# A change to a kernel

A Trainium2 kernel in raw Bass. Each change is traced through the code before it is run; then its result is given, and at the end why.

## The inputs

The reference program's inputs, by name, type and shape:

~~~text
L0_attn_hidden_states: float32 [2, 1024, 256]
L0_attn_Wqkv_w: float32 [4096, 256]
L0_attn_Wqkv_b: float32 [4096]
L0_attn_lambda_q1: float32 [128]
L0_attn_lambda_k1: float32 [128]
L0_attn_lambda_q2: float32 [128]
L0_attn_lambda_k2: float32 [128]
L0_attn_subln_w: float32 [256]
L0_attn_out_w: float32 [256, 2048]
L0_attn_out_b: float32 [256]
L0_ffn_W1: float32 [1024, 256]
L0_ffn_W2: float32 [256, 1024]
L0_ffn_W3: float32 [1024, 256]
L1_attn_Wq: float32 [256, 256]
L1_attn_bq: float32 [256]
L1_attn_Wk: float32 [256, 256]
L1_attn_bk: float32 [256]
L1_attn_Wv: float32 [256, 256]
L1_attn_bv: float32 [256]
L1_attn_Wo: float32 [256, 256]
L1_attn_bo: float32 [256]
L1_ffn_w12: float32 [8, 256, 256]
L1_ffn_w3: float32 [8, 256, 128]
L1_ffn_router_w: float32 [8, 256]
L1_ffn_expert_bias: float32 [8]
L1_ffn_sw1: float32 [1024, 256]
L1_ffn_sw2: float32 [1024, 256]
L1_ffn_sw3: float32 [256, 1024]
~~~

## The kernel

This version passes the check below. Parts that the changes do not touch are left out, as marked.

~~~python
from contextlib import ExitStack
import itertools
import numpy as np
import concourse.bass as bass
from concourse import mybir
F32 = mybir.dt.float32
F32R = mybir.dt.float32r
BF16 = mybir.dt.bfloat16
I32 = mybir.dt.int32
U32 = mybir.dt.uint32
ACT = mybir.ActivationFunctionType
ALU = mybir.AluOpType
AX = mybir.AxisListType
P = 128
B, T, HID = 2, 1024, 256
NT = T // P
KC = HID // P
HALF = 512
EPS = 1e-5
D0 = 128
GROUPS0 = 4
HEADS0 = 8
E0 = 2 * D0
LAMBDA_INIT = float(0.8 - 0.6 * np.exp(-0.3 * 1))
SCALE0 = float(D0 ** -0.5)
# ... lines 26 to 33 stand in the diff
DATA_ROW, LOW_ROW = 4, 36
PAIRS1 = HEADS1 // 2
K_PAIRS, Q_PAIRS = 4, 3
# ... lines 37 to 44 left out
MAX_ROW = 0
# ... lines 46 to 66 left out
def program(nc, d, ctx):
    def sem(name):
        return ctx.enter_context(nc.semaphore(name))
    def sb(name, shape, dt=F32, scope=ctx):
        return scope.enter_context(nc.sbuf_tensor(name, shape, dt))
    ps = [ctx.enter_context(nc.psum_tensor(f"ps{i}", [P, 2 * HALF], F32)) for i in range(4)]
# ... lines 73 to 75 left out
    X = sb("X", [P, NT, ROW])
    XT_h = sb("XT_h", [P, KC, T], F32R)
    XT_l = sb("XT_l", [P, KC, T], F32R)
    ident_r = sb("ident_r", [P, P], F32R)
    ident = ident_r[:].bitcast(F32)
# ... lines 81 to 84 left out
    eps_col = sb("eps_col", [P, 1])
# ... lines 86 to 88 left out
    neglam = sb("neglam", [P, 1])
    Wa_raw = sb("Wa_raw", [P, KC, PROJ0])
# ... lines 91 to 93 left out
    bva = sb("bva", [P, E0])
    st = sb("st", [P, NT, 6])
    mv = sb("mv", [P, NT, 2])
    sd = sb("sd", [P, NT])
    rstd = sb("rstd", [P, NT])
# ... lines 99 to 105 stand in the diff
        with ExitStack() as r:
            Xn = sb("Xn", [P, NT, HID], F32, r)
        Q_h = sb("Q_h", [P, 2, 2, T], F32R, s)
# ... lines 109 to 115 stand in the diff
        nmax = sb("nmax", [P, 4, 2], F32, s)
        lsum = sb("lsum", [P, 4, 2], F32, s)
# ... lines 118 to 124 stand in the diff
        Wo_l = sb("Wo_l", [P, 4, HID], F32R, s)
        with ExitStack() as r:
            ramp = sb("ramp", [P, HEADS1 * T // P], F32, r)
            ramp_hl = sb("ramp_hl", [P, 2, HEADS1 * T // P], F32R, r)
# ... lines 129 to 136 left out
        w2a, w2b = O[:, :, 2, :], O[:, :, 3, :]
        On = [sb(f"On{i}", [P, 2, E0], F32, s) for i in range(2)]
# ... lines 139 to 152 left out
        both = sb("both", [P, NT, EXPERTS], BF16, r)
# ... lines 154 to 223 left out
    wo_in = sem("wo_in")
# ... lines 225 to 245 left out
    wa_lo = sem("wa_lo")
# ... lines 247 to 251 left out
    s_ready = [sem("s_ready0"), sem("s_ready1")]
    nmax_ready = [sem("nmax_ready0"), sem("nmax_ready1")]
# ... lines 254 to 259 stand in the diff
    pt_lo = sem("pt_lo")
    pv_done = sem("pv_done")
    o_done = sem("o_done")
    sq_done = sem("sq_done")
# ... lines 264 to 270 stand in the diff
    ot_ps = sem("ot_ps")
    ot_hi = sem("ot_hi")
    ot_lo = sem("ot_lo")
# ... lines 274 to 359 left out
    def tile(i, n=P):
        return slice(i * n, (i + 1) * n)
# ... lines 362 to 366 left out
    def out_bank(t, alone):
        return ring[0] if alone and t % 2 else ps[3][:, HALF:]
    ORDER_LAST = (0, 1, 2, 3, 5, 7, 6, 4)
    def q_tile(n, last):
        return ORDER_LAST[n - NT] if last and n >= NT else n % NT
    def root_cols(a, half):
        return a.rearrange("p (h t) -> p h t", h=2)[:, :, tile(half, NT // 2)]
    def v_bank(t):
        return ps[3 - t % 2][:, HALF:HALF + E0]
# ... lines 376 to 388 stand in the diff
        return [("t", i) for i in (t + late,) if i < NT] + [("y", t - 1 + late)]
    def bank1(i):
        return ps[i // 2][:, tile(i % 2, HALF)]
# ... lines 392 to 428 left out
        kind, n = A_PIECES[j][0], int(A_PIECES[j][1])
# ... lines 430 to 440 left out
        kind, i, n = name[0], int(name[1]), int(name[2:] or 0)
# ... lines 442 to 455 left out
        for n, kb, a, z in piece:
# ... lines 457 to 491 left out
    def _(sp):
        def load_wa(g):
            sp.dma_start(Wa_raw[:], d["wa"][g]).then_inc(wa_in, 16)
# ... lines 495 to 497 left out
        def load_key_rows(b, p, cols, done):
            half, slot = p // 4, p % K_PAIRS
            for h in (2 * p, 2 * p + 1):
                at, heads = h % 2 * SLOT1, slice(h % 8 * D1, h % 8 * D1 + D1)
                for row, src in ((at + DATA_ROW, QK_h), (at + DATA_ROW + D1, QK_h), (at + LOW_ROW, QK_l)):
                    sp.dma_start(KS[row:row + D1, slot, cols].bitcast(F32),
                                 src[heads, 2 * half + 1, cols].bitcast(F32)).then_inc(done, 16)
# ... lines 505 to 525 left out
        def load_query_rows(b, p, cols, done):
            half, slot = p // 4, p % Q_PAIRS
            for h in (2 * p, 2 * p + 1):
                at, heads = h % 2 * SLOT1, slice(h % 8 * D1, h % 8 * D1 + D1)
                for row, src in ((at + DATA_ROW, QK_h), (at + DATA_ROW + D1, QK_l), (at + LOW_ROW, QK_h)):
                    sp.dma_start(QS[row:row + D1, 2 * slot + h % 2, cols].bitcast(F32),
                                   src[heads, 2 * half, cols].bitcast(F32)).then_inc(done, 16)
# ... lines 533 to 536 left out
        def load_queries(b, p):
            if p >= Q_PAIRS:
                sp.wait_ge(t_ready, TURNED1 * (PAIRS1 * b + p - Q_PAIRS + 1))
                sp.nop(nofuse=True)
            load_query_ones(p, qs_in[p % Q_PAIRS])
            if p == 4:
                sp.wait_ge(u_lo, 8 * b + 8)
                sp.nop(nofuse=True)
            load_query_rows(b, p, slice(0, T), qs_in[p % Q_PAIRS])
# ... lines 546 to 551 left out
                load_x_half(b, h)
        def load_x_half(b, h):
# ... lines 554 to 560 stand in the diff
                t = slice(q * (NT // STORES), (q + 1) * (NT // STORES))
                sp.dma_start(d["out"][b].rearrange("(t p) n -> p t n", p=P)[:, t], X[:, t, 0:HID]).then_inc(out_done, 16)
        def group_loads(b, g):
# ... lines 564 to 571 stand in the diff
        load_x_half(0, 1)
        sp.dma_start(Wa_raw[:, :, K_COLS], d["wa"][0][:, :, K_COLS]).then_inc(wk_in, 16)
        sp.dma_start(Wa_raw[:, :, 2 * D0:], d["wa"][0][:, :, 2 * D0:]).then_inc(wa_in, 16)
# ... lines 575 to 581 left out
        sp.dma_start(ramp[:], d["ramp"].rearrange("h (c n) -> (h c) n", n=HEADS1 * T // P)).then_inc(ramp_in, 16)
        sp.dma_start(d["krows"][0:2], d["ones"]).then_inc(rows_out, 16)
        sp.dma_start(d["qrows"], d["qconst"]).then_inc(rows_out, 16)
        for b in range(B):
# ... lines 586 to 592 left out
            if b == 0:
                sp.wait_ge(rows_ready, 2)
# ... lines 595 to 605 stand in the diff
            sp.wait_ge(pv_done, GROUPS0 * STEPS0 * (b + 1))
            for c in range(CH_F0):
# ... lines 608 to 624 left out
            sp.nop(nofuse=True)
# ... lines 626 to 633 left out
            for t in range(0, NT, 2):
                sp.dma_start(yg[:, t:t + 2], d["ys"][0:TOP * T].rearrange("(t p c) n -> p t (c n)", p=P, c=TOP)[:, t:t + 2]).then_inc(
# ... lines 636 to 641 left out
    def _(pe):
# ... lines 643 to 662 left out
        def project0(it, u):
            if isinstance(it, int) and it == 0:
                if u in (0, 4, UNITS0):
                    pe.wait_ge(wa_lo, 2 + (0, 4, UNITS0).index(u))
            elif u == 0:
                pe.wait_ge(wa_lo, 4 * it + 4)
# ... lines 669 to 683 left out
        def out_transpose(it, t, alone=False):
            pe.wait_ge(on_done, NT * it + t + 1)
# ... lines 686 to 691 left out
        def out_product(it, t):
            if t == 0:
                pe.wait_ge(wo_lo, it + 2)
            pe.wait_ge(ot_lo, NT * it + t + 1)
            for c in range(4):
                mm = pass3(pe, ring[t % 2 * 2 + 1][:, 0:HID], OT_h[t % 2][:, c, :], OT_l[t % 2][:, c, :], Wo_h[:, c, :],
                           Wo_l[:, c, :], c == 0, c == 3)
            mm.then_inc(y_mm, 1)
        def turn_w2(q):
# ... lines 701 to 706 left out
            nc.tensor.matmul(ps[3][:, HALF:], hada[:], Wo_h[:, n, :], start=True, stop=False)
            nc.tensor.matmul(ps[3][:, HALF:], hada[:], Wo_l[:, n, :], start=False, stop=True).then_inc(pre_pe, 1)
        def attn0_group(b, g, out, last):
            it = b * GROUPS0 + g
            def project_out(s, late):
                for kind, t in out0(s, late) if out else ():
                    if kind == "t":
                        out_transpose(it - 1, t)
# ... lines 715 to 720 stand in the diff
                if out and n == NT + NT // 2:
                    pe.wait_ge(y_added, 3 * NT * b + NT * g)
                if n == 0:
                    pe.wait_ge(pj_dve, UNITS_IT * it + UNITS0)
                for m in range(2):
                    if n >= 1:
                        pe.wait_ge(nmax_ready[m], STEPS0 * it + n)
                    for a, z in key_span(i):
                        mm = pass3(pe, ps[m][:, a:z], Q_h[:, h, m, tile(i)], Q_l[:, h, m, tile(i)],
                                   K_h[:, m, a:z], K_l[:, m, a:z], True, True)
                    mm.then_inc(s_ready[m], 1)
            def weigh_values(n):
                i = q_tile(n, last)
                if n < NT:
                    pe.wait_ge(v_lo, NT * it + n + 1)
                pe.wait_ge(pt_lo, STEPS0 * it + n + 1)
                if n >= 1:
                    pe.wait_ge(o_done, STEPS0 * it + n)
                for kb in range(i + 1):
                    mm = pass3(pe, ps[3][:, 0:E0], PT_h[n % 2][:, tile(kb)], PT_l[n % 2][:, tile(kb)], V_h[:, kb, :], V_l[:, kb, :],
                               kb == 0, kb == i)
                mm.then_inc(pv_done, 1)
            def transpose_p(n):
                if n >= 1:
                    pe.wait_ge(pt_lo, STEPS0 * it + n)
                pe.wait_ge(p_ready, STEPS0 * it + n + 1)
# ... lines 747 to 757 stand in the diff
                if s != NT:
                    scores(s)
# ... lines 760 to 767 stand in the diff
                if b == 0 and not out and s in W2_TURN:
                    turn_w2(W2_TURN.index(s))
            for kind, n in tail0(last):
                if kind == "u":
                    if n % 2 == 0 and n < 4:
                        pe.wait_ge(nmax_ready[n // 2], STEPS0 * it + STEPS0)
# ... lines 774 to 778 left out
                elif kind == "v":
                    weigh_values(n)
        def attn0_out(b):
            it = b * GROUPS0 + GROUPS0 - 1
# ... lines 783 to 962 left out
        def max_rows(b, p, half):
            G = PAIRS1 * b + p
# ... lines 965 to 976 left out
        def attn1_pair(b, p):
            G = PAIRS1 * b + p
# ... lines 979 to 998 left out
            def weigh_values(p, k):
                G = PAIRS1 * b + p
                pe.wait_ge(t_used, TURNED1 * G + max(v_needs(k)) + 1 + RING1)
                if k == 0:
                    pe.wait_ge(ots_done, G + 1)
                if k == 0 and p == 0:
                    pe.wait_ge(vb_done, NT * b + NT)
                for r, c, kb, n, q in v_group(k):
                    cut = P if kb == 2 * q + 1 else 0
                    j, off = T_AT[n, kb, q]
                    at = pt_slot(p, j) + off
                    mm = nc.tensor.matmul(bank1(6)[32 * c:32 * c + 32, n * 2 * P + cut:(n + 1) * 2 * P],
                                          Vs[:, kb, 2 * p + n, :], PT[:, at + cut:at + 2 * P], start=r == 0, stop=True,
                                          skip_group_check=True, tile_position=(0, 32 * c))
                mm.then_inc(pv1_done, 1)
            def output(G):
                pe.wait_ge(ots_done, G + 2)
                if p < PAIRS1:
                    pe.wait_ge(n_done, 4 * G + 8)
                else:
                    pe.wait_ge(o1_done, G)
                for blk in range(4):
                    mm = nc.tensor.transpose(bank1(7)[:, tile(blk)], OTs[:, tile(blk)], ident[:])
                mm.then_inc(o_ps, 1)
# ... lines 1023 to 1110 left out
    def _(act):
        def x_parts(b, k, h):
            for j in (2 * h, 2 * h + 1):
                act.wait_ge(xt_ps, LN_B // 2 * b + 4 * k + j + 1)
                nc.scalar.copy(XT_h[:, :, tile(j, 2 * P)], x_bank(k, j).rearrange("p (c n) -> p c n", c=KC)).then_inc(xt_hi, 1)
        def ln_sqrt(b, k, h):
            act.wait_ge(ln_ag, LN_B * b + NT * k + 4 * h + 4)
            nc.scalar.activation(sd[:, tile(h, 4)], mv[:, tile(h, 4), 1], ACT.Sqrt, bias=eps_col[:]).then_inc(ln_sd, 1)
        def split_wa(it, i):
            if i == 0:
                act.wait_ge(wa_in, 16 * it + 16)
                q = slice(2 * D0, UNITS0 // 2 * D0)
                nc.scalar.mul(Wa_raw[:, :, q], Wa_raw[:, :, q], SCALE0).then_inc(wa_scaled, 1)
                act.wait_ge(wa_scaled, it)
            part = (slice(None), i // 2, tile(i % 2, PROJ0 // 2))
            nc.scalar.copy(Wa_h[part], Wa_raw[part]).then_inc(wa_hi, 1)
# ... lines 1127 to 1130 left out
        def take0(it, u):
            if u < UNITS0:
                act.wait_ge(pj_mm, UNITS_IT * it + u + 1)
# ... lines 1134 to 1147 stand in the diff
        def take_w2(q):
            act.wait_ge(pre_pe, q + 1)
            nc.scalar.mul(w2a[:, tile(q, 2), :], ps[3][:, HALF:].rearrange("p (c n) -> p c n", c=2),
                          float((CH_F0 * P) ** -0.5)).then_inc(w2_ready, 1)
        def attn0_group(b, g, out, last):
            it = b * GROUPS0 + g
# ... lines 1154 to 1157 left out
            def high(n):
                w = (q_tile(n, last) + 1) * P
                act.wait_ge(pt_ps, STEPS0 * it + n + 1)
                if n >= 2:
                    act.wait_ge(pv_done, STEPS0 * it + n - 1)
                nc.scalar.copy(PT_h[n % 2][:, 0:w], ps[2][:, 0:w]).then_inc(pt_hi, 1)
            def squares(n):
                act.wait_ge(o_done, STEPS0 * it + n + 1)
                act.wait_ge(sq_done, STEPS0 * it + n + 1)
# ... lines 1167 to 1178 stand in the diff
                    nc.scalar.activation(e[:, 0:w], e[:, 0:w], ACT.Exp, scale=-1.0, bias=nmax[:, s % 4, m:m + 1],
                                         accum_out=lsum[:, s % 4, m:m + 1]).then_inc(exp_done[m], 1)
# ... lines 1181 to 1188 stand in the diff
                if s == STEPS0 - 1:
                    scale_ba(it + 1)
# ... lines 1191 to 1198 left out
            for kind, n in tail0(last):
                if kind == "u":
                    take0(it + 1, n)
                elif kind == "t":
# ... lines 1203 to 1222 stand in the diff
                out_high(it, t, True)
                if t >= NT // 2 and t % 2 == 0:
                    ffn_split(b, (t - NT // 2) // 2)
        def ffn_split(b, c):
# ... lines 1227 to 1229 left out
            nc.scalar.copy(Fw_h[c % FW_RING][:], Fw_raw[c % 2][:]).then_inc(fw_hi, 1)
        def silu(b, s):
            act.wait_ge(gate_mm, STEPS * b + s + 1)
            act.wait_ge(gu_used, STEPS * b + s + 1)
            nc.scalar.activation(silu_g[s % 2][:], ps[2 + s % 2][:, 0:HALF], ACT.Silu).then_inc(silu_done, 1)
        def hidden_high(b, s):
            act.wait_ge(down_mm, STEPS * b + s + 1)
            act.wait_ge(gu_used, STEPS * b + s + 3)
            nc.scalar.copy(H_h[s % H_RING][:], Hf[s % 2][:]).then_inc(h_hi, 1)
        def ffn(b, first, last, k):
            for s in range(first, last):
# ... lines 1241 to 1260 left out
        def split_experts(b, i):
# ... lines 1262 to 1264 left out
            for e in (2 * i, 2 * i + 1):
                nc.scalar.copy(E_h[:, e], E_raw[:, e]).then_inc(er_hi, 1)
        def routed(b):
            N = TILES * b
            for i in range(TILES + 4):
                k = i
                if k < TILES:
# ... lines 1272 to 1274 left out
                    nc.scalar.copy(xr_h[k % 2][:], xt_bank[k % 2][:, 0:HID].rearrange("p (c n) -> p c n", c=KC)).then_inc(rx_hi, 1)
                k = i - 3
                if 0 <= k < TILES:
# ... lines 1278 to 1280 left out
                    nc.scalar.copy(hr_h[k % 2][:], gated_bank(k)).then_inc(rh_hi, 1)
# ... lines 1282 to 1314 left out
        def attn1_pair(b, p):
            G = PAIRS1 * b + p
            for kind, n in slot1(p):
                if kind == "t":
# ... lines 1319 to 1322 left out
                    nc.scalar.activation(PT[:, at:at + HALF], bank1(RING1 + n % RING1), ACT.Exp,
                                         scale=SCALE1).then_inc(t_used, 1)
# ... lines 1325 to 1334 left out
        def router(b):
            act.wait_ge(lg_t, b + 1)
            nc.scalar.activation(ta[:], ps[1][:].rearrange("p (t n) -> p t n", t=NT)[:, :, 0:EXPERTS], ACT.Exp,
                                 scale=-1.0).then_inc(sig_exp, 1)
        def high_wa(cols, n, ready, scale=1.0):
# ... lines 1340 to 1347 left out
        for b in range(B):
# ... lines 1349 to 1364 left out
            for kind, n in FIRST1:
# ... lines 1366 to 1375 left out
                elif kind == "V":
                    act.wait_ge(v1_mm, NT * b + n + 1)
                    nc.scalar.copy(Vs[:, n, :, 0:D1], value1_bank(n).rearrange("p (h e) -> p h e", h=HEADS1)).then_inc(v1_done, 1)
# ... lines 1379 to 1383 left out
            nc.scalar.copy(Rw_h[:], Rw_raw[:]).then_inc(rw_hi, 1)
# ... lines 1385 to 1395 left out
    def _(dve):
# ... lines 1397 to 1413 left out
        def layernorm(b, k, h):
            n = 8 * b + 2 * k + h + 1
            dve.wait_ge(ln_sd, n)
            nc.vector.reciprocal(rstd[:, tile(h, 4)], sd[:, tile(h, 4)]).then_inc(ln_rs, 1)
            dve.wait_ge(ln_rs, n)
            for t in range(4 * h, 4 * h + 4):
                nc.vector.tensor_scalar(X[:, t, 0:HID], X[:, t, 0:HID], mv[:, t, 0:1], rstd[:, t:t + 1], ALU.subtract,
                                        ALU.mult).then_inc(ln_done, 1)
# ... lines 1422 to 1435 left out
        def take0(it, u):
            h, l = (K_h, K_l) if u < 4 else (Q_h, Q_l)
            at = (slice(None), u // 2) if u < 4 else (slice(None), (u - 4) // 4, (u - 4) // 2 % 2)
            at += (tile(u % 2, HALF),)
            dve.wait_ge(pj_hi, UNITS0 * it + u + 1)
# ... lines 1441 to 1459 stand in the diff
                                    OT_h[t % 2][:].bitcast(F32), ALU.subtract).then_inc(ot_lo, 1)
        def split_ramp():
# ... lines 1462 to 1465 left out
        def sum_w2(n):
# ... lines 1467 to 1474 left out
            nc.vector.tensor_tensor(o[:, :, n % 2], v[:, :, 0], v[:, :, 1], ALU.subtract if n % 2 else ALU.add).then_inc(pre_dve, 1)
        def low_w2(half):
            dve.wait_ge(pre_act, half + 2)
            nc.vector.tensor_tensor(Wo_l[:], w2b[:, tile(half, CH_F0 // 2)], Wo_h[:].bitcast(F32), ALU.subtract).then_inc(pre_dve, 1)
        def mask_parts(scores, negated, w):
# ... lines 1480 to 1482 left out
            added = bass.AP(zeros.tensor, zeros.offset, [list(zeros.ap[0]), [P, 2], [1, w // 2]])
            return *(a[:, 0:w].rearrange("p (c n) -> p c n", c=2) for a in (scores, negated)), added
        def attn0_group(b, g, out, last):
            it = b * GROUPS0 + g
            def project_out(s, late):
                for kind, t in out0(s, late) if out else ():
                    if kind == "t":
                        out_low(it - 1, t)
                    else:
                        dve.wait_ge(y_mm, NT * (it - 1) + t + 1)
                        nc.vector.tensor_tensor(X[:, t, 0:HID], ring[t % 2 * 2 + 1][:, 0:HID], X[:, t, 0:HID],
                                                ALU.add).then_inc(y_added, 1)
            def mix(n):
# ... lines 1496 to 1509 stand in the diff
                nc.vector.tensor_tensor(PT_l[n % 2][:, 0:w], ps[2][:, 0:w], PT_h[n % 2][:, 0:w].bitcast(F32),
                                        ALU.subtract).then_inc(pt_lo, 1)
            def output(n):
                dve.wait_ge(pv_done, STEPS0 * it + n + 1)
                nc.vector.tensor_scalar(O[:, q_tile(n, last), bass.ds(g % 2 * 2 + n // NT, 1), :],
# ... lines 1515 to 1546 stand in the diff
                        add_experts(b - 1, *{5: (0, 2), 6: (1, 0), 7: (1, 1), 13: (1, 2)}[s])
                    elif s >= 14:
# ... lines 1549 to 1556 left out
            mix(STEPS0 - 1)
            for kind, n in tail0(last):
                if kind == "u":
                    take0(it + 1, n)
                elif kind == "t":
# ... lines 1562 to 1579 stand in the diff
            def next_tile(t):
                if 1 <= t < NT - 1:
# ... lines 1582 to 1585 left out
        def gated(b, s):
            dve.wait_ge(silu_done, STEPS * b + s + 1)
            dve.wait_ge(up_mm, STEPS * b + s + 1)
            nc.vector.tensor_tensor(Hf[s % 2][:], ps[2 + s % 2][:, HALF:], silu_g[s % 2][:], ALU.mult).then_inc(gu_used, 1)
# ... lines 1590 to 1605 left out
        def take(b, h):
# ... lines 1607 to 1609 left out
            for t in range(4 * h, 4 * h + 4):
                ins = residual(b, 3, t, out_tile(t))
            ins.then_inc(y_taken, 1)
# ... lines 1613 to 1621 left out
        def add_experts(b, h, part):
# ... lines 1623 to 1627 left out
            for t in range(4 * h, 4 * h + 4) if part < TOP else ():
                if part:
                    dve.wait_ge(y_first, NT * b + t + 1)
                ins = nc.vector.scalar_tensor_tensor(out=X[:, t, 0:HID], in0=yg[:, t, part * HID:(part + 1) * HID],
                                                     scalar=share[:, part, t:t + 1], in1=X[:, t, 0:HID], op0=ALU.mult, op1=ALU.add)
                ins.then_inc(z_done if part and not shared_last else y_first, 1)
# ... lines 1634 to 1714 left out
        def row_max(G, j):
# ... lines 1716 to 1719 left out
            for n, i, a, z in parts:
# ... lines 1721 to 1723 left out
                if z == (i + 1) * P:
                    ins = nc.vector.tensor_tensor_reduce(out=masked[:, j % RING1, cols], in0=scores,
                                                         in1=causal[:, CAUSAL - (z - a):], scale=-1.0, scalar=3e38, op0=ALU.add,
                                                         op1=ALU.min, accum_out=dst)
                else:
                    ins = nc.vector.tensor_reduce(dst, scores, AX.X, ALU.max, negate=True)
                at += z - a
            ins.then_inc(a_used, 1)
        def max_cols(G, h):
# ... lines 1733 to 1737 left out
            high, low = (nmax1_cols[:, tiles, MAX_ROW + i::SLOT1] for i in range(2))
# ... lines 1739 to 1741 left out
        def attn1_pair(b, p):
            G = PAIRS1 * b + p
            def output(G, p):
                turned = bank1(7).rearrange("p (k c e) -> p k c e", k=4, c=4)
                dve.wait_ge(o_ps, G + 1)
                nc.vector.reciprocal(rsum1[:], turned[:, :, :, D1]).then_inc(rs1_done, 1)
                dve.wait_ge(rs1_done, G + 1)
                for n in range(2):
                    dst = O1[:, :, tile(2 * p + n, D1)].rearrange("p (c k) e -> p k c e", k=2)
                    blocks = tile(n, 2)
                    if n:
                        dst = dst[:, :, ::-1]
                    ins = nc.vector.tensor_tensor(dst, turned[:, blocks, :, 0:D1],
                                                  rsum1[:, blocks].unsqueeze(3).to_broadcast([P, 2, 4, D1]), ALU.mult)
                ins.then_inc(o1_done, 1)
# ... lines 1757 to 1848 left out
        def low_wa(n, cols, scale=None):
            dve.wait_ge(wa_hi, n)
            raw, high = Wa_raw[:, :, cols], Wa_h[:, :, cols].bitcast(F32)
# ... lines 1852 to 1855 left out
        def lambdas():
# ... lines 1857 to 1860 left out
            for k in range(2):
                nc.vector.tensor_tensor_reduce(out=lam_prod[:, k, :], in0=lam_in[:, 2 * k, :], in1=lam_in[:, 2 * k + 1, :],
                                               scale=1.0, scalar=0.0, op0=ALU.mult, op1=ALU.add,
# ... lines 1864 to 1872 left out
        low_wa(4, V_COLS).then_inc(wa_lo, 1)
        for b in range(B):
# ... lines 1875 to 1882 left out
            if b == 0:
                dve.wait_ge(pre_act, 1)
                nc.vector.scalar_tensor_tensor(out=neglam[:], in0=lam_exp[:, 1:2], scalar=-LAMBDA_INIT, in1=lam_exp[:, 0:1],
                                               op0=ALU.add, op1=ALU.subtract).then_inc(pre_dve, 1)
# ... lines 1887 to 1926 left out
    def _(pool):
        def low(dst, full, high):
            return nc.gpsimd.tensor_tensor(dst, full, high.bitcast(F32), ALU.subtract)
        def split_wa(it, i):
            pool.wait_ge(wa_hi, 4 * it + i + 1)
            part = (slice(None), i // 2, tile(i % 2, PROJ0 // 2))
            low(Wa_l[part], Wa_raw[part], Wa_h[part]).then_inc(wa_lo, 1)
        def scale_wo(it):
# ... lines 1935 to 1962 stand in the diff
                    scale_wo(it)
# ... lines 1964 to 1970 stand in the diff
                pool.nop(nofuse=True)
# ... lines 1972 to 1975 left out
            low(Fw_l[c % FW_RING][:], Fw_raw[c % 2][:], Fw_h[c % FW_RING][:]).then_inc(fw_lo, 1)
        def last_normalise(b, t):
            it, g = b * GROUPS0 + GROUPS0 - 1, GROUPS0 - 1
            if t in (2, NT // 2):
                pool.wait_ge(or_done, 2 * it + t // (NT // 2) + 1)
                pool.nop(nofuse=True)
            pool.wait_ge(ot_ps, NT * it + max(2, t - 1))
            pool.nop(nofuse=True)
            for h in range(2):
                root = NT + t if h else ORDER_LAST[t]
                ins = nc.gpsimd.tensor_scalar(On[t % 2][:, h, :], O[:, ORDER_LAST[t], g % 2 * 2 + h, :],
                                              orstd[:, root:root + 1], 1.0, ALU.mult, ALU.mult)
            ins.then_inc(on_done, 1)
# ... lines 1989 to 1992 left out
        def add_bias(row):
            nc.gpsimd.tensor_tensor(X[:, :, 0:HID], X[:, :, 0:HID], rows_bc[:, row, :].unsqueeze(1).to_broadcast([P, NT, HID]),
                                    ALU.add).then_inc(xb_done, 1)
# ... lines 1996 to 2005 left out
        def split_wb(it):
            pool.wait_ge(wb_hi, it + 1)
            low(Wb_l[:], Wb_raw[:], Wb_h[:]).then_inc(wb_lo, 1)
# ... lines 2009 to 2017 left out
        for b in range(B):
# ... lines 2019 to 2025 left out
            pool.wait_ge(y_added, 3 * NT * b + (GROUPS0 - 2) * NT)
# ... lines 2027 to 2031 left out
            low(Wv_l[:], Wv_raw[:], Wv_h[:]).then_inc(wv_lo, 1)
# ... lines 2033 to 2070 left out
def kernel(**inputs):
# ... lines 2072 to 2077 left out
    w, bias = a["L0_attn_Wqkv_w"], a["L0_attn_Wqkv_b"]
# ... lines 2079 to 2141 left out
~~~

## The check

Each version is built for the chip and then run in the instruction-level simulator with its race detector on. The run must end, and the outputs must be finite and agree with the reference within bounds. A version can fail by a data race, a semaphore race, a deadlock, NaN or inf, wrong values, a read of memory that it has not written, or a refusal by the build. The simulator fills memory that was never written with NaN and refuses most reads of bytes that still belong to an earlier tile.

## Change 1, to the kernel above

~~~diff
--- before.py
+++ after.py
@@ -26,8 +26,10 @@
 PROJ0 = 2 * D0 + 2 * 2 * D0 + E0
 UNITS0 = 12
 SPLIT_STEPS = (8, 9, 10, 11)
-ON_STEPS = {7: (2,), 8: (3, 4), 9: (5, 6), 10: (7,)}
+ON_STEPS = {3: (0,), 4: (1,), 7: (2,), 8: (3, 4), 9: (5, 6), 10: (7,)}
 STEPS0 = 2 * NT
+E1_RING = 3
+TURN_LAG, WEIGH_LAG = 3, 4
 CAUSAL = HALF + P
 HEADS1, D1 = 16, 16
 SLOT1 = 64
@@ -99,7 +101,7 @@
     with ExitStack() as s:
         O = sb("O", [P, NT, 4, E0], F32, s)
         ssq = sb("ssq", [P, 2 * STEPS0], F32, s)
-        orms = sb("orms", [P, 2, STEPS0], F32, s)
+        orms = sb("orms", [P, STEPS0], F32, s)
         orstd = sb("orstd", [P, STEPS0], F32, s)
         K_h = sb("K_h", [P, 2, T], F32R, s)
         K_l = sb("K_l", [P, 2, T], F32R, s)
@@ -109,7 +111,7 @@
         Q_l = sb("Q_l", [P, 2, 2, T], F32R, s)
         V_h = sb("V_h", [P, NT, E0], F32R, s)
         V_l = sb("V_l", [P, NT, E0], F32R, s)
-        E1 = [sb(f"E1_{i}", [P, T], F32, s) for i in range(2)]
+        E1 = [sb(f"E1_{i}", [P, T], F32, s) for i in range(E1_RING)]
         E2 = [sb(f"E2_{i}", [P, T], F32, s) for i in range(2)]
         PT_h = [sb(f"PT_h{i}", [P, T], F32R, s) for i in range(2)]
         PT_l = [sb(f"PT_l{i}", [P, T], F32R, s) for i in range(2)]
@@ -118,7 +120,7 @@
         rsum = sb("rsum", [P, 8, 2], F32, s)
         mixc = sb("mixc", [P, 4], F32, s)
         sq_junk = sb("sq_junk", [P, E0], BF16, s)
-        Wo_raw = sb("Wo_raw", [P, 4, HID], F32, s)
+        Wo_raw = Wa_raw[:, 0].rearrange("p (c n) -> p c n", n=HID)
         with ExitStack() as r:
             yg = sb("yg", [P, NT, TOP * HID], F32, r)
         Wo_h = sb("Wo_h", [P, 4, HID], F32R, s)
@@ -254,6 +256,7 @@
     exp_done = [sem("exp_done0"), sem("exp_done1")]
     rsum_ready = sem("rsum_ready")
     mix_ready = sem("mix_ready")
+    mix_scaled = sem("mix_scaled")
     p_ready = sem("p_ready")
     pt_ps = sem("pt_ps")
     pt_hi = sem("pt_hi")
@@ -264,7 +267,6 @@
     wo_scaled = sem("wo_scaled")
     wo_hi = sem("wo_hi")
     wo_lo = sem("wo_lo")
-    or_var = sem("or_var")
     or_act = sem("or_act")
     or_done = sem("or_done")
     on_done = sem("on_done")
@@ -376,13 +378,13 @@
     def tail0(last):
         u = [("u", i) for i in range(UNITS0)]
         if last:
-            return [("t", STEPS0 - 2), ("r", 0), ("v", STEPS0 - 3), ("n", 0), ("n", 1), ("t", STEPS0 - 1), ("o", 0),
-                    ("v", STEPS0 - 2), ("o", 1), ("v", STEPS0 - 1)]
-        return [("t", STEPS0 - 2), *u[0:2], ("v", STEPS0 - 3), *u[2:4], ("t", STEPS0 - 1), ("v", STEPS0 - 2), ("r", 0),
-                *u[4:9], ("v", STEPS0 - 1), *u[9:10], ("r", 1), *u[10:]]
+            return [("t", STEPS0 - 3), ("v", STEPS0 - 4), ("t", STEPS0 - 2), ("r", 0), ("v", STEPS0 - 3), ("n", 0), ("n", 1),
+                    ("t", STEPS0 - 1), ("o", 0), ("v", STEPS0 - 2), ("o", 1), ("v", STEPS0 - 1)]
+        return [("t", STEPS0 - 3), *u[0:2], ("v", STEPS0 - 4), *u[2:4], ("t", STEPS0 - 2), ("v", STEPS0 - 3), ("r", 0),
+                *u[4:6], ("t", STEPS0 - 1), ("v", STEPS0 - 2), *u[6:9], ("v", STEPS0 - 1), *u[9:10], ("r", 1), *u[10:]]
     def out0(s, late):
         t = 2 * (s - NT) + 1
-        if s == NT - 1:
+        if s == NT - 2:
             return [] if late else [("t", 0)]
         if not NT <= s < NT + NT // 2:
             return []
@@ -554,7 +556,14 @@
             sp.dma_start(Xn[:, tile(h, NT // 2)], d["x"][b].rearrange("(t p) n -> p t n", p=P)[:, tile(h, NT // 2)]).then_inc(x_in[h], 16)
         def next_wa(b, g):
             sp.wait_ge(wa_lo, 4 * (b * GROUPS0 + g) + 4)
+            sp.nop(nofuse=True)
+            sp.wait_ge(wo_lo, b * GROUPS0 + g + 1)
+            sp.nop(nofuse=True)
             load_wa(g + 1)
+        def load_wo(b, g):
+            sp.wait_ge(wa_lo, 4 * (b * GROUPS0 + g) + 8)
+            sp.nop(nofuse=True)
+            sp.dma_start(Wo_raw, d["wo0"][g]).then_inc(wo_in, 16)
         def store(b):
             for q in range(STORES):
                 sp.wait_ge(ln_done, LN_B * b + LN_B - NT + (q + 1) * (NT // STORES))
@@ -564,8 +573,6 @@
             it = b * GROUPS0 + g
             sp.wait_ge(pj_dve, it * UNITS_IT + UNITS_IT)
             sp.nop(nofuse=True)
-            sp.wait_ge(wo_lo, it + 1)
-            sp.dma_start(Wo_raw[:], d["wo0"][g]).then_inc(wo_in, 16)
             load_ba(g + 1)
         load_x_half(0, 0)
         sp.dma_start(ident_raw[:], d["ident"]).then_inc(ident_in, 16)
@@ -595,11 +602,14 @@
                 for i in range(2):
                     sp.dma_start(d["krows"][2 + i].rearrange("h (c n) -> (h c) n", n=HEADS1 * T // P),
                                  ramp_hl[:, i].bitcast(F32)).then_inc(rows_out, 16)
+            load_wo(b, 0)
+            if b == 0:
                 sp.wait_ge(w2_ready, 4)
                 sp.dma_start(d["w2s"].rearrange("c p n -> p c n"), w2a).then_inc(rows_out, 16)
             with sp.Fori(1, GROUPS0) as g:
                 next_wa(b, g)
                 group_loads(b, g)
+                load_wo(b, g)
             if b == 0:
                 sp.wait_ge(rows_out, 80)
             sp.dma_start(d["xs"], d["xs0"]).then_inc(xs_init, 16)
@@ -715,6 +725,8 @@
                     else:
                         if t >= 2:
                             pe.wait_ge(y_added, 3 * NT * b + NT * (g - 1) + t - 1)
+                        elif t == 0:
+                            pe.wait_ge(nmax_ready[0], STEPS0 * it + NT)
                         out_product(it - 1, t)
             def scores(n):
                 h, i = n // NT, q_tile(n, last)
@@ -747,11 +759,11 @@
                 if n == NT // 2:
                     pe.wait_ge(pj_dve, UNITS_IT * it + UNITS_IT)
                 for kb in range(q_tile(n, last) + 1):
-                    mm = nc.tensor.transpose(ps[2][:, tile(kb)], E1[n % 2][:, tile(kb)], ident[:])
+                    mm = nc.tensor.transpose(ps[2][:, tile(kb)], E1[n % E1_RING][:, tile(kb)], ident[:])
                 mm.then_inc(pt_ps, 1)
             for s in range(STEPS0):
-                if s >= 2:
-                    transpose_p(s - 2)
+                if s >= TURN_LAG:
+                    transpose_p(s - TURN_LAG)
                 if s == 0:
                     for t in v_tiles(s):
                         project0(it, UNITS0 + t)
@@ -760,8 +772,8 @@
                 for t in v_tiles(s) if s else ():
                     project0(it, UNITS0 + t)
                 project_out(s, 0)
-                if s >= 3:
-                    weigh_values(s - 3)
+                if s >= WEIGH_LAG:
+                    weigh_values(s - WEIGH_LAG)
                 if s == NT:
                     scores(s)
                 project_out(s, 1)
@@ -1134,14 +1146,24 @@
                 dst = K_h[:, u // 2, tile(u % 2, HALF)] if u < 4 else \
                     Q_h[:, (u - 4) // 4, (u - 4) // 2 % 2, tile(u % 2, HALF)]
                 nc.scalar.activation(dst, ring[u % 4], ACT.Identity, bias=ba[:, u // 2:u // 2 + 1]).then_inc(pj_hi, 1)
-        def out_root(it, half):
-            act.wait_ge(or_var, 2 * it + half + 1)
-            nc.scalar.activation(root_cols(orms[:, 1], half), root_cols(orms[:, 0], half), ACT.Sqrt).then_inc(or_act, 1)
+        def out_root(it, g, half):
+            act.wait_ge(sq_done, STEPS0 * it + (STEPS0 if half else STEPS0 - NT // 2) + 1)
+            act.nop(nofuse=True)
+            nc.scalar.activation(root_cols(orms[:], half), root_cols(ssq[:, bass.ds(g % 2 * STEPS0, STEPS0)], half), ACT.Sqrt,
+                                 scale=1.0 / E0, bias=eps_col[:]).then_inc(or_act, 1)
         def out_high(it, t, alone=False):
             if t >= 2:
                 act.wait_ge(y_mm, NT * it + t - 1)
             act.wait_ge(ot_ps, NT * it + t + 1)
             nc.scalar.copy(OT_h[t % 2][:], out_bank(t, alone).rearrange("p (c n) -> p c n", c=4)).then_inc(ot_hi, 1)
+        def out_normalise(it, g, t):
+            if t == 0:
+                act.wait_ge(or_done, 2 * it + 1)
+            for h in range(2):
+                root = h * NT + t
+                ins = nc.scalar.activation(On[t % 2][:, h:h + 1, :], O[:, t, bass.ds(g % 2 * 2 + h, 1), :], ACT.Copy,
+                                           scale=orstd[:, root:root + 1])
+            ins.then_inc(on_done, 1)
         def high_w2(half):
             act.wait_ge(pre_dve, W2_SUMMED)
             nc.scalar.copy(Wo_h[:], w2b[:, tile(half, CH_F0 // 2)]).then_inc(pre_act, 1)
@@ -1167,12 +1189,12 @@
                 nc.scalar.activation(sq_junk[:].unsqueeze(1), O[:, q_tile(n, last), bass.ds(g % 2 * 2 + n // NT, 1), :], ACT.Square,
                                      accum_out=ssq[:, bass.ds(g % 2 * STEPS0 + n, 1)]).then_inc(sq_done, 1)
             for s in range(STEPS0):
-                if s >= 2:
-                    high(s - 2)
+                if s >= TURN_LAG:
+                    high(s - TURN_LAG)
                 w = (q_tile(s, last) + 1) * P
                 if s == NT:
                     project_out(s, 0)
-                for m, e in ((0, E1[s % 2]), (1, E2[s % 2])):
+                for m, e in ((0, E1[s % E1_RING]), (1, E2[s % 2])):
                     if m == 1 and s != NT:
                         project_out(s, 0)
                     act.wait_ge(nmax_ready[m], STEPS0 * it + s + 1)
@@ -1181,8 +1203,8 @@
                 for t in v_tiles(s):
                     act.wait_ge(pj_dve, UNITS_IT * it + UNITS0 + t + 1)
                     nc.scalar.copy(V_h[:, t, :], O[:, t, bass.ds(g % 2 * 2 + 1, 1), :]).then_inc(v_hi, 1)
-                if s >= 4:
-                    squares(s - 4)
+                if s > WEIGH_LAG:
+                    squares(s - WEIGH_LAG - 1)
                 project_out(s, 1)
                 if s in SPLIT_STEPS:
                     split_wa(it + 1, SPLIT_STEPS.index(s))
@@ -1203,20 +1225,22 @@
                     high(n)
                 elif kind == "o":
                     out_high(it, n, True)
+                elif kind == "n":
+                    out_normalise(it, g, n)
                 elif kind == "r":
                     if n == 1:
                         squares(STEPS0 - 1)
-                    out_root(it, n)
+                    out_root(it, g, n)
                 elif kind == "v":
                     if n == STEPS0 - (3 if last else 2):
                         if out:
                             act.wait_ge(y_mm, NT * it)
                         act.wait_ge(wo_scaled, KC * it + KC)
-                        nc.scalar.copy(Wo_h[:], Wo_raw[:]).then_inc(wo_hi, 1)
+                        nc.scalar.copy(Wo_h[:], Wo_raw).then_inc(wo_hi, 1)
                     squares(n - 1)
             if last:
                 squares(STEPS0 - 1)
-                out_root(it, 1)
+                out_root(it, g, 1)
         def attn0_out(b):
             it = b * GROUPS0 + GROUPS0 - 1
             for t in range(2, NT):
@@ -1441,19 +1465,10 @@
             nc.vector.scalar_tensor_tensor(out=l[at], in0=ring[u % 4], scalar=ba[:, u // 2:u // 2 + 1],
                                            in1=h[at].bitcast(F32), op0=ALU.add,
                                            op1=ALU.subtract).then_inc(pj_dve, 1)
-        def out_mean(it, g, half):
-            dve.wait_ge(sq_done, STEPS0 * it + (STEPS0 if half else STEPS0 - NT // 2) + 1)
-            nc.vector.tensor_scalar(root_cols(orms[:, 0], half), root_cols(ssq[:, bass.ds(g % 2 * STEPS0, STEPS0)], half),
-                                    1.0 / E0, EPS, ALU.mult, ALU.add).then_inc(or_var, 1)
         def out_rstd(it, half):
             dve.wait_ge(or_act, 2 * it + half + 1)
-            nc.vector.reciprocal(root_cols(orstd[:], half), root_cols(orms[:, 1], half)).then_inc(or_done, 1)
+            nc.vector.reciprocal(root_cols(orstd[:], half), root_cols(orms[:], half)).then_inc(or_done, 1)
             dve.wait_ge(or_done, 2 * it + half + 1)
-        def out_normalise(it, g, t):
-            for h in range(2):
-                ins = nc.vector.tensor_scalar(On[t % 2][:, h:h + 1, :], O[:, t, bass.ds(g % 2 * 2 + h, 1), :],
-                                              orstd[:, h * NT + t:h * NT + t + 1], None, ALU.mult)
-            ins.then_inc(on_done, 1)
         def out_low(it, t, alone=False):
             dve.wait_ge(ot_hi, NT * it + t + 1)
             nc.vector.tensor_tensor(OT_l[t % 2][:], out_bank(t, alone).rearrange("p (c n) -> p c n", c=4),
@@ -1496,14 +1511,8 @@
                 dve.wait_ge(exp_done[1], STEPS0 * it + n + 1)
                 nc.vector.reciprocal(rsum[:, n % 8, :], lsum[:, n % 4, :]).then_inc(rsum_ready, 1)
                 dve.wait_ge(rsum_ready, STEPS0 * it + n + 1)
-                nc.vector.scalar_tensor_tensor(out=mixc[:, n % 4:n % 4 + 1], in0=rsum[:, n % 8, 1:2],
-                                               scalar=lsum[:, n % 4, 0:1], in1=neglam[:], op0=ALU.mult,
-                                               op1=ALU.mult).then_inc(mix_ready, 1)
-                w = (q_tile(n, last) + 1) * P
-                e1, e2 = E1[n % 2][:, 0:w], E2[n % 2][:, 0:w]
-                dve.wait_ge(mix_ready, STEPS0 * it + n + 1)
-                nc.vector.scalar_tensor_tensor(out=e1, in0=e2, scalar=mixc[:, n % 4:n % 4 + 1], in1=e1, op0=ALU.mult,
-                                               op1=ALU.add).then_inc(p_ready, 1)
+                nc.vector.tensor_scalar(mixc[:, n % 4:n % 4 + 1], rsum[:, n % 8, 1:2], lsum[:, n % 4, 0:1], neglam[:],
+                                        ALU.mult, ALU.mult).then_inc(mix_ready, 1)
             def low(n):
                 w = (q_tile(n, last) + 1) * P
                 dve.wait_ge(pt_hi, STEPS0 * it + n + 1)
@@ -1515,32 +1524,34 @@
                                         ps[3][:, 0:E0].unsqueeze(1), rsum[:, n % 8, 0:1], None,
                                         ALU.mult).then_inc(o_done, 1)
             for s in range(STEPS0):
+                if s >= 1:
+                    mix(s - 1)
                 if out and s == 2:
                     if last:
                         dve.wait_ge(xb_done, 2 * b + 1)
                     else:
                         dve.wait_ge(xd_in, 16 * b + 16)
-                if s >= 2:
-                    low(s - 2)
+                if s >= TURN_LAG:
+                    low(s - TURN_LAG)
                 if s == NT:
                     project_out(s, 0)
-                    output(s - 3)
-                for m, e in ((0, E1[s % 2]), (1, E2[s % 2])):
+                    output(s - WEIGH_LAG)
+                for m, e in ((0, E1[s % E1_RING]), (1, E2[s % 2])):
+                    if m == 1 and s >= 2:
+                        dve.wait_ge(p_ready, STEPS0 * it + s - 1)
                     dve.wait_ge(s_ready[m], STEPS0 * it + s + 1)
                     dve.nop(nofuse=True)
                     scores, negated, added = mask_parts(ps[m], e, (q_tile(s, last) + 1) * P)
                     nc.vector.tensor_tensor_reduce(out=negated, in0=scores, in1=added, scale=-1.0, scalar=3e38, op0=ALU.add,
                                                    op1=ALU.min, accum_out=nmax[:, s % 4, m:m + 1]).then_inc(nmax_ready[m], 1)
-                if s >= 1:
-                    mix(s - 1)
                 for t in v_tiles(s):
                     dve.wait_ge(pj_mm, UNITS_IT * it + UNITS0 + t + 1)
                     nc.vector.tensor_tensor(O[:, t, bass.ds(g % 2 * 2 + 1, 1), :], v_bank(t).unsqueeze(1),
                                             bva[:].unsqueeze(1), ALU.add).then_inc(pj_dve, 1)
                 if s != NT:
                     project_out(s, 0)
-                    if s >= 3:
-                        output(s - 3)
+                    if s >= WEIGH_LAG:
+                        output(s - WEIGH_LAG)
                 project_out(s, 1)
                 if b and not out:
                     if s in (5, 6, 7, 13):
@@ -1562,18 +1573,13 @@
                     low(n)
                 elif kind == "o":
                     out_low(it, n, True)
-                elif kind == "r":
-                    out_mean(it, g, n)
-                    if not last:
-                        out_rstd(it, n)
-                elif kind == "n":
-                    if n == 0:
-                        out_rstd(it, 0)
-                    out_normalise(it, g, n)
+                elif kind == "r" and not last:
+                    out_rstd(it, n)
+                elif kind == "n" and n == 0:
+                    out_rstd(it, 0)
                 elif kind == "v":
                     output(n)
             if last:
-                out_mean(it, g, 1)
                 out_rstd(it, 1)
         def attn0_out(b):
             it = b * GROUPS0 + GROUPS0 - 1
@@ -1935,28 +1941,34 @@
             pool.wait_ge(wo_in, 16 * it + 16)
             pool.nop(nofuse=True)
             for c in range(KC):
-                w = Wo_raw[:].rearrange("p (h c) n -> p c h n", c=KC)[:, c]
+                w = Wo_raw.rearrange("p (h c) n -> p c h n", c=KC)[:, c]
                 nc.gpsimd.tensor_scalar(w, w, subln[:, c:c + 1], 1.0, ALU.mult, ALU.mult).then_inc(wo_scaled, 1)
         def out_normalise(it, g, t):
-            if t >= 2:
+            if t == 0:
+                pool.wait_ge(or_done, 2 * it + 2)
+                pool.nop(nofuse=True)
+            elif t >= 2:
                 pool.wait_ge(ot_ps, NT * it + t - 1)
                 pool.nop(nofuse=True)
             scales = orstd[:].rearrange("p (h t) -> p h t", h=2)[:, :, t:t + 1].to_broadcast([P, 2, E0])
             nc.gpsimd.tensor_tensor(On[t % 2][:], O[:, t, bass.ds(g % 2 * 2, 2), :], scales, ALU.mult).then_inc(on_done, 1)
         def attn0_group(b, g, out, last):
             it = b * GROUPS0 + g
-            if out:
-                pool.wait_ge(or_done, 2 * it)
+            for n in range(STEPS0):
+                for t in ON_STEPS.get(n, ()) if out else ():
+                    out_normalise(it - 1, g + 1, t)
+                w = (q_tile(n, last) + 1) * P
+                e1, e2 = E1[n % E1_RING][:, 0:w], E2[n % 2][:, 0:w]
+                pool.wait_ge(mix_ready, STEPS0 * it + n + 1)
                 pool.nop(nofuse=True)
-                for t in range(2):
-                    out_normalise(it - 1, g + 1, t)
-            for n in range(STEPS0):
+                nc.gpsimd.tensor_scalar(e2, e2, mixc[:, n % 4:n % 4 + 1], 1.0, ALU.mult,
+                                        ALU.mult).then_inc(mix_scaled, 1)
+                pool.wait_ge(mix_scaled, STEPS0 * it + n + 1)
+                nc.gpsimd.tensor_tensor(e1, e1, e2, ALU.add).then_inc(p_ready, 1)
                 for t in v_tiles(n):
                     pool.wait_ge(v_hi, NT * it + t + 1)
                     low(V_l[:, t, :].unsqueeze(1), O[:, t, bass.ds(g % 2 * 2 + 1, 1), :],
                         V_h[:, t, :].unsqueeze(1)).then_inc(v_lo, 1)
-                for t in ON_STEPS.get(n, ()) if out else ():
-                    out_normalise(it - 1, g + 1, t)
                 if n in SPLIT_STEPS:
                     split_wa(it + 1, SPLIT_STEPS.index(n))
                 if last and n == STEPS0 - 2:
@@ -1964,7 +1976,7 @@
             if not last:
                 scale_wo(it)
             pool.wait_ge(wo_hi, it + 1)
-            low(Wo_l[:], Wo_raw[:], Wo_h[:]).then_inc(wo_lo, 1)
+            low(Wo_l[:], Wo_raw, Wo_h[:]).then_inc(wo_lo, 1)
         def ffn_split(b, c):
             if c in EARLY:
                 pool.wait_ge(fw_in[c % 2], CHUNKS * 16 * b + (c + 2 - c % 2) * 16)
~~~

### Trace

1. Hunks in order.
 - Constants: `ON_STEPS` gains steps 3 and 4; `E1_RING = 3`, `TURN_LAG, WEIGH_LAG = 3, 4`.
 - `orms` loses one of its two planes; `E1` gains a third buffer; `Wo_raw` becomes a view of `Wa_raw[:, 0]`.
 - Semaphore `mix_scaled` added, `or_var` removed.
 - `tail0` and `out0` reordered; first output transpose now at step 6.
 - SP: `next_wa` waits on `wo_lo`; new `load_wo`; the Wo load leaves `group_loads`.
 - PE: wait before `out_product(0)`; new lags.
 - ACT: `out_root` reads `ssq` directly; new ACT `out_normalise`.
 - DVE: `out_mean` and `out_normalise` removed; `mix` only makes `rsum` and `mixc`, and runs before the masks; wait on `p_ready`.
 - Pool: scales E2 and adds it to E1; normalises tiles 0 and 1 at steps 3 and 4.

2. Space. `E1` adds T x 4 = 4096 bytes; removing `Wo_raw` frees 4 x 256 x 4 = 4096; `orms` frees 64. The total does not grow. `Wa_raw[:, 0]` has PROJ0 = 256 + 512 + 256 = 1024 columns, exactly 4 x 256, so the rearranged view fits.

3. Does the Wo/Wa sharing race? `wa_lo` starts at 4 for it = 0, and `split_wa(it+1, 0..3)` raises it to 4*it+8. `load_wo` waits for 4*it+8, so all Pool reads of Wa_raw are finished, and each followed the ACT copy through `wa_hi`. The other way, `next_wa(b, g)` waits `wo_lo` for it+1. PE wants `wo_lo` it+2 for group it's weights, so it+1 means that group it-1's last Pool read of Wo_raw has ended; the ACT copy preceded it through `wo_hi`. For it = 1 the value is 2, for it = 7 it is 8. `wo_in` still rises by 16 per group, matching `16 * it + 16`. Both directions are ordered.

4. Can SP deadlock there? Group 1: `next_wa` waits for the end of group 0's Wo work; `load_wo(b,1)` waits for splits at steps 8 to 11, which need the Wa load just issued. Pool's `scale_wo` comes after step 11 (step 14 in the last group). No cycle. The first batch's `next_wa(b, 0)` call and the initial `wo_lo` increment are left out; the old `group_loads` also needed `wo_lo` at 1 for it = 0. The w2s store now sits behind `load_wo(0,0)`, late in group 0. It reads O slot 2, which group 1 writes from `output(0)`; the completion wait that orders this is not printed.

5. E1 ring. DVE writes `E1[s % 3]` at step s. The last reader is the PE transpose of step s-3. DVE runs `low(s-3)` first, waiting `pt_hi`, which ACT raised after `pt_ps`. At s = 3 that is step 0; at s = 15, step 12. Across groups, steps 13, 14 and 15 are drained by the tail's "t" entries. Closed.

6. E2 has two buffers. Before writing `E2[s % 2]`, DVE waits `p_ready` for 16it+s-1, so steps 0..s-2 are finished on Pool, including the add that reads E2. At s = 2 the count is 1, which covers step 0. For s = 0 and 1 the preceding tail's transposes waited for every `p_ready`.

7. Pool's new pair. `tensor_scalar(e2, e2, mixc, 1.0)` uses only SBUF operands, with an fp32 pointer scalar and an immediate, the form `scale_wo` uses. It waits `mix_ready`, which DVE raises after `exp_done[1]`; the Trainium skill's PSUM page states ScalarE's queue is strict FIFO, but issue order alone is not completion. The E1 exponential precedes the E2 one on ACT, and the transposes read E1 only after Pool's add. The old DVE mix read E1 behind the same `exp_done[1]` wait, and no line weakens that chain. The add waits `mix_scaled` at 16it+n+1, one increment per step. `mixc[:, n % 4]` is rewritten four steps on; at mix(s-1) the earlier `p_ready` wait covers steps through s-3, beyond s-5. The value is rsum1*lsum0*neglam, the same as before.

8. Loop cycle test at step 8. Pool n = 8 first needs `ot_ps` for tiles 1 and 2, both PE step 8. Those need `on_done` 2 and 3, from n = 4 and n = 7. Tile 2 at n = 7 needs tile 0's transpose, PE step 6. DVE does not need Pool's mix(8) until m = 1 of step 10. PE step 9 needs p_ready of step 6, step 10 that of step 7, step 11 that of step 8. At n = 9, tiles 5 and 6 need transposes 3 and 4 (PE step 9); at n = 10, tile 7 needs transpose 5 (step 10). It moves forward.

9. Is `out_product(0)` safe in `ring[1]`? The added wait, `nmax_ready[0]` at 16it+8, covers the mask reading step 7's scores. The late product 1 follows `scores(8)`, which waits for `nmax_ready[1]` at 16it+8. If the ring is ps[0]/ps[1] halves, which is not printed, both are guarded.

10. The transpose of tile 0 at step 6 writes `ps[3][:, HALF:]`, also `v_bank` of even tiles. The wait for all of `pj_dve` is inside `transpose_p(4)`, formerly step 6 and now step 7, so it no longer precedes this write (formerly step 7). What else orders it? `scores(6)` waits for DVE's masks of step 5, which follow `v_tiles(4)`. Thus V tiles from steps up to 4 are safe; an even tile projected at step 5 would not be. The old `transpose_p(4)` at step 6 stood before `v_tiles(6)`, so all eight tiles are projected by step 5. Two a step ends at step 3 and is safe. `v_tiles` and the rest of `out_transpose` are left out; this stays the main risk.

11. Tail, last group: t13, v12, t14, r0, v13, n0, n1, t15, and so on. `high(13)` needs `pv_done` 12, which is weigh(11) at step 15. `high(14)` needs weigh(12), `high(15)` weigh(13); each stands earlier on PE. `squares(11)` is issued at v12; with the initial 1, `sq_done` reaches 13, and r0 waits for 12 + 1. Half 1 waits for 17, after `squares(15)`. In other groups r0 follows v13 and r1 follows v15, likewise satisfied.

12. `out_root` gives sqrt(ssq/256 + eps), the old mean and root, provided `eps_col` holds EPS. DVE's reciprocal waits `or_act`. ACT's `out_normalise` waits `or_done` 2it+1, reads O rows 0 and 1 (steps 0, 1, 8, 9, whose `o_done` was waited in `squares`), and writes On[0] and On[1], whose earlier transposes ACT saw through `ot_ps`. A [P,1] pointer scale is a legal ACTIVATE operand. Pool's `last_normalise` starts with `ot_ps` at least 2. Closed.

13. Pool's tiles 0 and 1 wait `or_done` at 2*it of the current group, raised in the previous tail. `orms` columns of the two halves are distinct, and reuse is a group later, after DVE's masks. Closed.

14. Weighing: no printed line yields a cycle, unwritten read or wrong count. The riskiest access is the step-6 transpose into `ps[3]` upper; `nmax_ready` in `scores(6)` closes it for V tiles through step 4. The forecast is a pass, with a data race there or in the w2s store as the alternative.

Verdict before the run: it passes the check (chance of passing: 74 in 100).

### Result

The version passed the check. It also gave the right result on a Trainium2 chip.

## Why change 1 passed

A near version failed with a data race:

~~~text
PsumBankConflict: PSUM bank conflict (core 0): PE WRITE(ps0) and the earlier DVE READ(ps0) both use PSUM bank 1, partitions 0-31, and nothing orders them: the earlier instruction is DVE instruction #251 and engine PE is only synchronized with DVE instructions through #250.
[cut]
~~~

From that version to this one:

~~~diff
--- before.py
+++ after.py
@@ -726,4 +726,6 @@
                         if t >= 2:
                             pe.wait_ge(y_added, 3 * NT * b + NT * (g - 1) + t - 1)
+                        elif t == 0:
+                            pe.wait_ge(nmax_ready[0], STEPS0 * it + NT)
                         out_product(it - 1, t)
             def scores(n):
@@ -1147,4 +1149,5 @@
         def out_root(it, g, half):
             act.wait_ge(sq_done, STEPS0 * it + (STEPS0 if half else STEPS0 - NT // 2) + 1)
+            act.nop(nofuse=True)
             nc.scalar.activation(root_cols(orms[:], half), root_cols(ssq[:, bass.ds(g % 2 * STEPS0, STEPS0)], half), ACT.Sqrt,
                                  scale=1.0 / E0, bias=eps_col[:]).then_inc(or_act, 1)
~~~

The weakest place is the first output product at step 8. `out0` moves `("t", 0)` to `NT - 2`, so DVE's `out_low` of tile 0 now runs in step 6, before step 7's masks. PE issues `out_product(it - 1, 0)` at step 8 before `scores(8)`, into `ring[1]`. Its `ot_lo` wait therefore no longer covers DVE's step 7 read of `ps[0]`, 1024 columns wide. PE's latest other DVE wait there, `pt_lo` in `transpose_p(5)`, reaches only `low(4)`, which DVE issues just before that mask.

The line that holds is `pe.wait_ge(nmax_ready[0], STEPS0 * it + NT)`: count 16it+8 is met only when step 7's `m == 0` mask has completed. In the kernel before the change, tile 0's `out_low` came at step 7 after the masks, so `ot_lo` protected the bank.

The near version lacks this line. Its message names a PE write and a DVE read of `ps0`, bank 1, one DVE instruction beyond what PE waited for. #251 is likely that mask and #250 likely `low(4)`; `ring` is not printed. The rule that two engines may not touch one bank and quadrant unordered comes from the message and the Trainium skill's PSUM page. The passing version also gave the right result on the chip.

The trace in hindsight. The forecast was right. Step 9 decided it: it found the wait at 16it+8, tied it to step 7's scores, and showed product 1 covered by `scores(8)`. Step 9 assumed the placement of `ring`, which is left out; the message's `ps0` bank 1 agrees. Step 14 ranked the step 6 transpose into `ps[3]` as riskiest, whereas the near version broke at step 9's place. Step 10 rested on the left-out `v_tiles`, and step 4 on a left-out completion wait for the `w2s` store; the passing run reported no race at either, though the ordering lines remain unseen.

To carry over. When a change moves a producer to an earlier pipeline step, check every consumer's wait on it for other accesses that it used to cover by queue position, such as a PSUM bank read issued between the old and new places.
